# A change to a kernel

A Trainium2 kernel in raw Bass. Each change is traced through the code before it is run; then its result is given, and at the end why.

## The inputs

From the reference program:

~~~python
kernel_name = 'mk_seq_postln_d1_jaxref_r8_812c93'
~~~

The reference program's inputs, by name, type and shape:

~~~text
L0_attn_hidden_states: float32 [4, 256, 256]
L0_attn_W_in: float32 [10304, 256]
L0_attn_conv_w: float32 [6144, 4]
L0_attn_conv_b: float32 [6144]
L0_attn_dt_bias: float32 [64]
L0_attn_A_log: float32 [64]
L0_attn_D: float32 [64]
L0_attn_norm_weight: float32 [4096]
L0_attn_W_out: float32 [256, 4096]
L0_ffn_sim_matrix: float32 [256, 32]
L0_ffn_gates: float32 [32]
L0_ffn_w_q: float32 [32, 64, 256]
L0_ffn_w_k: float32 [32, 64, 256]
L0_ffn_w_v: float32 [32, 64, 256]
L0_ffn_o_weights: float32 [32, 64, 256]
~~~

## The kernel

This version passes the check below. Parts that the changes do not touch are left out, as marked.

~~~python
from contextlib import ExitStack
import concourse.bass as bass
from concourse import mybir
F32 = mybir.dt.float32
F32R = mybir.dt.float32r
BF16 = mybir.dt.bfloat16
ALU = mybir.AluOpType
ACT = mybir.ActivationFunctionType
AX_X = mybir.AxisListType.X
P = 128
BATCH, SEQ, DM = 4, 256, 256
TOK = BATCH * SEQ
NTT = TOK // P
KT = DM // P
HEADS, HD, NSTATE, GROUPS = 64, 64, 128, 8
HG = HEADS // GROUPS
PAIRS = HG // 2
GCH = HG * HD
XT = GCH // P
CONV_T = XT + 2
NT = CONV_T + XT
TAPS = 4
BLK = 3 * P
NPART = 3
HALF = TOK // 2
EPS = 1e-5
EXPERTS, EH = 32, 64
QUART = 4
EHQ = EH // QUART
TOPK = EXPERTS // 2
NEG = -3.4028234663852886e38
CONV_U = 2 * CONV_T
GATE_U = 2 * XT
UNITS = CONV_U + GATE_U
QS = BATCH * PAIRS
BESIDE = [
    [("u", 0), ("x0", 1), ("u", 1)], [("x1", 1), ("u", 2)], [("s", 1), ("u", 3)], [("u", 4)],
    [("x0", 2), ("u", 5)], [("x1", 2), ("u", 6)], [("s", 2), ("u", 7)], [("q", 0), ("oa", 0)],
    [("ob", 0), ("x0", 3)], [("x1", 3), ("u", 8)], [("s", 3), ("u", 9)], [("q", 1), ("oa", 1)],
    [("ob", 1)], [("u", 10)], [("u", 11)], [("q", 2), ("oa", 2)],
]
MISC = ([("x0", 0), ("x1", 0), ("s", 0)]
        + [use for step in BESIDE for use in step if use[0] not in ("u", "ob")] + [("q", 3), ("oa", 3)])
MISCS = len(MISC)
MISC_AT = {use: i for i, use in enumerate(MISC)}
DT_STEPS, CS_STEPS, LN2 = 3, 29, 47
LN1, V_SEQ, V_NORM, V_EXP, V_ROUTE = 19, 28, 29, 46, 50
CONSTS = 15
def kernel_body(nc, xT, x_rows, w_in, w_dt, conv_wb, dt_bias, a_log, d_norm,
                          w_out, sim, gates, w_v, w_o, out):
    with ExitStack() as ctx:
        def sb(name, shape, dt=F32):
            return ctx.enter_context(nc.sbuf_tensor(name, shape, dt))
        def sem(name):
            return ctx.enter_context(nc.semaphore(name))
        cs_l_dram = nc.dram_tensor("cs_l_dram", (BATCH, NPART, HEADS, BLK), BF16, kind="Internal").ap()
        cs_s_dram = nc.dram_tensor("cs_s_dram", (BATCH, NPART, HEADS, SEQ), BF16, kind="Internal").ap()
# ... lines 58 to 65 left out
        cs_l = [sb(f"cs_l{k}", [2 * NPART, HG, BLK], BF16) for k in range(2)]
        cs_s = [sb(f"cs_s{k}", [2 * NPART, HG, SEQ], BF16) for k in range(2)]
        mix = [sb(f"mix{k}", [P, 2, BLK]) for k in range(2)]
        score = [sb(f"score{k}", [P, BLK]) for k in range(2)]
        y = [sb(f"y{k}", [P, XT, SEQ]) for k in range(2)]
        squares = sb("squares", [P, XT, SEQ])
        sq_half = sb("sq_half", [P, 2, SEQ])
        sq_sum = sb("sq_sum", [P, SEQ])
        wo_raw = sb("wo_raw", [P, XT, DM])
        wo_nw = sb("wo_nw", [P, XT, DM])
        acc = sb("acc", [P, NTT, DM])
        res = sb("res", [P, NTT, DM])
        dt_tok = sb("dt_tok", [P, NTT, HEADS])
        ident = sb("ident", [P, P])
        mask = sb("mask", [P, BLK])
        ones = sb("ones", [P, P])
        taps_of = [sb(f"taps{k}", [P, CONV_T, TAPS + 1]) for k in range(2)]
        dnw = [sb(f"dnw{k}", [P, 2, XT]) for k in range(2)]
# ... lines 84 to 104 left out
        def head_rows(t, k, w=TOK):
            return t[0:HEADS, k * TOK:k * TOK + w]
# ... lines 107 to 117 left out
        NB = EHQ * QUART * BATCH
# ... lines 119 to 123 left out
        def bank(name):
            return ctx.enter_context(nc.psum_tensor(name, [P, 512], F32))
        proj = [bank("proj0"), bank("proj1")]
        lmat = ctx.enter_context(nc.psum_tensor("lmat", [P, 2, 512], F32))
# ... lines 128 to 140 left out
        consts = sem("consts")
# ... lines 142 to 149 left out
        proj_ready = sem("proj_ready")
        tap_done = sem("tap_done")
        conv_done = sem("conv_done")
        gate_done = sem("gate_done")
        silu_done = sem("silu_done")
        misc_ready = sem("misc_ready")
        misc_free = sem("misc_free")
        l_ready = sem("l_ready")
        relu_done = sem("relu_done")
        exp_done = sem("exp_done")
        mix_done = sem("mix_done")
        y_ready = sem("y_ready")
        y_free = sem("y_free")
        gated = sem("gated")
        sq_done = sem("sq_done")
# ... lines 165 to 176 left out
        def misc_no(g, kind, b):
            return g * MISCS + MISC_AT[(kind, b)]
        def misc_bank(kind, b):
            return misc[MISC_AT[(kind, b)] % 2]
        def conv_tile(k, j):
            return conv[k][:, j * TOK:(j + 1) * TOK]
        block = ctx.enter_context(nc.Block())
        @block.sync
        def _(sp):
# ... lines 186 to 188 left out
            sp.dma_start(alog[:, :], a_log).then_inc(small_loaded, 16)
            sp.dma_start(w_raw[:, 0:NT * KT * P], w_in[0]).then_inc(w_loaded, 16)
            for k in range(2):
                sp.dma_start(taps_of[k][:, :, :], conv_wb[k]).then_inc(taps_loaded[k], 16)
            sp.dma_start(dnw[0][:, :, :], d_norm[0]).then_inc(dnw_loaded[0], 16)
            sp.dma_start(simw[:, :, :], sim).then_inc(small_loaded, 16)
            sp.dma_start(sig[:, :], gates).then_inc(small_loaded, 16)
# ... lines 196 to 203 left out
            sp.wait_ge(cs_stored, 2 * 16 * BATCH)
            sp.wait_ge(consts, CONSTS)
            def load_cs(g, b):
                h = slice(HG * g, HG * g + HG) if isinstance(g, int) else bass.ds(HG * g, HG)
                sp.dma_start(cs_l[b % 2][0:NPART, :, :], cs_l_dram[b, :, h, :]).then_inc(cs_loaded[b % 2], 16)
                sp.dma_start(cs_s[b % 2][NPART:2 * NPART, :, :], cs_s_dram[b, :, h, :]) \
                    .then_inc(cs_loaded[b % 2], 16)
            load_cs(0, 0)
            load_cs(0, 1)
            def step(g, k, weights, next_group):
                if weights:
                    sp.wait_ge(conv_done, CONV_U * (g + 1))
                    sp.dma_start(taps_of[k][:, :, :], conv_wb[g + 2]).then_inc(taps_loaded[k], 16)
                    sp.wait_ge(w_lo_done, 2 * g + 4)
                    sp.dma_start(w_raw[:, 0:NT * KT * P], w_in[g + 2]).then_inc(w_loaded, 16)
                if next_group:
                    sp.wait_ge(gated, 1 + BATCH * g)
                    sp.dma_start(dnw[1 - k][:, :, :], d_norm[g + 1]).then_inc(dnw_loaded[1 - k], 16)
                    sp.wait_ge(wo_scaled, g + 1)
                    sp.dma_start(wo_raw[:, :, :], w_out[g + 1]).then_inc(wo_loaded, 16)
                for b in range(BATCH):
                    if not next_group and b >= 2:
                        continue
                    sp.wait_ge(l_ready, QS * g + PAIRS * (b + 1))
                    if b < 2:
                        load_cs(g, b + 2)
                    else:
                        load_cs(g + 1, b - 2)
            with sp.Fori(0, (GROUPS - 2) // 2) as i:
                step(2 * i, 0, True, True)
                step(2 * i + 1, 1, True, True)
            step(GROUPS - 2, 0, False, True)
            sp.wait_ge(gated, 1 + BATCH * (GROUPS - 1))
            for q in range(QUART):
                sp.dma_start(wv_sb[32 * q:32 * q + 32], w_v[:, EHQ * q:EHQ * (q + 1), :]).then_inc(experts_loaded, 16)
# ... lines 239 to 248 left out
        def _(pe):
            def unit(n, u):
                j, half = (u // 2, u % 2) if u < CONV_U else \
                    (CONV_T + (u - CONV_U) % XT, (u - CONV_U) // XT)
                if u == 0:
                    pe.wait_ge(w_lo_done, 2 * n + 1)
                if u == CONV_U:
                    pe.wait_ge(w_lo_done, 2 * n + 2)
                if u in (0, 1):
                    if not (isinstance(n, int) and n == 0):
                        pe.wait_ge(gate_done, GATE_U * n - 1 + u)
                elif u < CONV_U + 2:
                    pe.wait_ge(conv_done, CONV_U * n + u - 1)
                else:
                    pe.wait_ge(gate_done, GATE_U * n + u - CONV_U - 1)
                parts = [(w, x, k) for k in range(KT) for w, x in ((w_hi, x_hi), (w_hi, x_lo), (w_lo, x_hi))]
                for i, (w, x, k) in enumerate(parts):
                    mm = pe.matmul(proj[u % 2][:, :], lhsT=w[:, j, k, :],
                                   rhs=x[:, k, half * HALF:(half + 1) * HALF],
                                   start=(i == 0), stop=(i == len(parts) - 1))
                mm.then_inc(proj_ready, 1)
            def misc_wait(g, kind, b):
                pe.wait_ge(misc_free, misc_no(g, kind, b) + 1)
            def turn(g, k, b, c):
                if b == 0 and c == 0:
                    pe.wait_ge(silu_done, 3 * g + 3)
                misc_wait(g, f"x{c}", b)
                for j in range(XT):
                    mm = pe.transpose(misc_bank(f"x{c}", b)[:, j * P:(j + 1) * P],
                                      conv_tile(k, j)[:, b * SEQ + c * P:b * SEQ + (c + 1) * P], ident[:, :])
                mm.then_inc(misc_ready, 1)
            def scores(g, k, b):
                misc_wait(g, "s", b)
                bt, ct = conv_tile(k, XT), conv_tile(k, XT + 1)
                t0 = b * SEQ
                pe.matmul(misc_bank("s", b)[:, 0:SEQ], lhsT=bt[:, t0:t0 + P], rhs=ct[:, t0:t0 + SEQ],
                          start=True, stop=True)
                pe.matmul(misc_bank("s", b)[:, SEQ:BLK], lhsT=bt[:, t0 + P:t0 + SEQ],
                          rhs=ct[:, t0 + P:t0 + SEQ], start=True, stop=True).then_inc(misc_ready, 1)
            def differences(g, q):
                b, p = q // PAIRS, q % PAIRS
                if p == 0:
                    pe.wait_ge(cs_loaded[b % 2], 32 * (2 * g + b // 2 + 1))
                pe.wait_ge(mix_done, QS * g + q + 1)
                for i in range(2):
                    h = 2 * p + i
                    pe.matmul(lmat[:, i, 0:SEQ], lhsT=cs_s[b % 2][:, h, 0:P],
                              rhs=cs_l[b % 2][:, h, 0:SEQ], start=True, stop=True)
                    mm = pe.matmul(lmat[:, i, SEQ:BLK], lhsT=cs_s[b % 2][:, h, P:SEQ],
                                   rhs=cs_l[b % 2][:, h, SEQ:BLK], start=True, stop=True)
                mm.then_inc(l_ready, 1)
            def mixed(g, q):
                b, p = q // PAIRS, q % PAIRS
                pe.wait_ge(mix_done, QS * g + q + 2)
                pe.wait_ge(y_free, QS * g + q + 1)
                yp = yps[q % 2]
                for i in range(2):
                    ch = slice((2 * p + i) * HD, (2 * p + i + 1) * HD)
                    pe.matmul(yp[i * HD:(i + 1) * HD, P:SEQ], lhsT=xdt[b % 2][:, 1, ch],
                              rhs=mix[q % 2][:, i, SEQ:BLK], start=True, stop=False,
                              skip_group_check=True)
                for i in range(2):
                    ch = slice((2 * p + i) * HD, (2 * p + i + 1) * HD)
                    mm = pe.matmul(yp[i * HD:(i + 1) * HD, 0:SEQ], lhsT=xdt[b % 2][:, 0, ch],
                                   rhs=mix[q % 2][:, i, 0:SEQ], start=False, stop=True,
                                   skip_group_check=True)
                mm.then_inc(y_ready, 1)
            def sum_squares(g, b):
                misc_wait(g, "q", b)
                pe.wait_ge(sqsum_done, BATCH * g + b + 1)
                for t in range(2):
                    mm = pe.matmul(misc_bank("q", b)[:, t:t + 1], lhsT=sq_sum[:, t * P:(t + 1) * P],
                                   rhs=ones[:, 0:1], start=True, stop=True)
                mm.then_inc(misc_ready, 1)
            def project_out(g, b, t):
                if t == 0:
                    misc_wait(g, "oa", b)
                    if b == 0:
                        pe.wait_ge(wo_scaled, g + 1)
                for j in range(XT):
                    mm = pe.matmul(misc_bank("oa", b)[:, t * DM:(t + 1) * DM],
                                   lhsT=y[b % 2][:, j, t * P:(t + 1) * P], rhs=wo_nw[:, j, :],
                                   start=(j == 0), stop=(j == XT - 1))
                if t == 1:
                    mm.then_inc(misc_ready, 1)
            def open_group(g, k):
                turn(g, k, 0, 0)
                turn(g, k, 0, 1)
                scores(g, k, 0)
                differences(g, 0)
            def step(g, k, project):
                for q in range(QS):
                    if q >= 1:
                        differences(g, q)
                        mixed(g, q - 1)
                    for what, i in BESIDE[q]:
                        if what == "u":
                            if project:
                                unit(g + 1, i)
                        elif what in ("x0", "x1"):
                            turn(g, k, i, int(what[1]))
                        elif what == "s":
                            scores(g, k, i)
                        elif what == "q":
                            sum_squares(g, i)
                        else:
                            project_out(g, i, ("oa", "ob").index(what))
                if project:
                    unit(g + 1, CONV_U)
                project_out(g, BATCH - 2, 1)
                mixed(g, QS - 1)
                if project:
                    unit(g + 1, CONV_U + 1)
                if project:
                    for u in range(CONV_U + 2, CONV_U + 6):
                        unit(g + 1, u)
                sum_squares(g, BATCH - 1)
                project_out(g, BATCH - 1, 0)
                if project:
                    unit(g + 1, CONV_U + 6)
                project_out(g, BATCH - 1, 1)
                if project:
                    unit(g + 1, CONV_U + 7)
                    open_group(g + 1, 1 - k)
            pe.wait_ge(x_lo_done, 1)
            pe.wait_ge(small_loaded, 16 * 5)
            for half in range(2):
                for k in range(KT):
                    mm = pe.matmul(proj[half][0:HEADS, :], lhsT=wdt[:, k, :],
                                   rhs=x_raw[:, k, half * HALF:(half + 1) * HALF],
                                   start=(k == 0), stop=(k == KT - 1))
                mm.then_inc(dt_ps, 1)
            pe.wait_ge(consts, CONSTS)
            pe.wait_ge(v_step, DT_STEPS)
            for t in range(NTT):
# ... lines 384 to 436 left out
            for b in range(BATCH):
# ... lines 438 to 445 left out
                if b == 1:
                    pe.wait_ge(tail_v, V_ROUTE + 3)
                    for bb in range(BATCH):
                        for k in range(KT):
                            mm = pe.transpose(lmat[0:EH, bb // 2, (bb % 2) * DM + k * P:(bb % 2) * DM + (k + 1) * P],
                                              woT[:, k, :, bb], ident[:, :])
                    mm.then_inc(wo_turned, 1)
            pe.wait_ge(tail_v, V_ROUTE + 4)
            for t in range(NTT):
# ... lines 455 to 458 left out
                pe.matmul(yps[t % 2][:, 0:DM], lhsT=comb[:, b, (t % 2) * P:(t % 2 + 1) * P],
                          rhs=wo_b[:, b, :], start=True, stop=True).then_inc(tail_pe, 1)
        @block.scalar
        def _(act):
            def split_hi(n, part):
                lo, hi = (0, CONV_T) if part == 0 else (CONV_T, NT)
                act.wait_ge(w_loaded, 16 * n + 16)
                if not (isinstance(n, int) and n == 0):
                    act.wait_ge(proj_ready, UNITS * n - (GATE_U if part == 0 else 0))
                act.activation(w_hi[:, lo:hi, :, :].rearrange("p t k c -> p (t k c)"),
                               w_raw[:, lo * KT * P:hi * KT * P], ACT.Copy).then_inc(w_hi_done, 1)
            def first_tap(n, k, u, loads):
                j, half = u // 2, u % 2
                if u == 0 and not (isinstance(n, int) and n < 1):
                    act.wait_ge(gated, 1 + BATCH * (n - 1))
                if u == 0:
                    act.wait_ge(taps_loaded[k], 16 * (loads + 1))
                act.wait_ge(proj_ready, UNITS * n + u + 1)
                act.activation(conv_tile(k, j)[:, half * HALF:(half + 1) * HALF], proj[u % 2][:, :], ACT.Identity,
                               bias=taps_of[k][:, j, TAPS:TAPS + 1],
                               scale=taps_of[k][:, j, TAPS - 1:TAPS]).then_inc(tap_done, 1)
            def silu(n, k, i):
                act.wait_ge(conv_done, CONV_U * n + 4 * (i + 1))
                v = conv[k][:, 2 * i * TOK:2 * (i + 1) * TOK]
                act.activation(v, v, ACT.Silu).then_inc(silu_done, 1)
            def gate_unit(n, u):
                half, j = u // XT, u % XT
                if j == 0:
                    if not (isinstance(n, int) and n == 0):
                        act.wait_ge(gated, 1 + BATCH * (n - 1) + 2 * half + 2)
                    elif half == 0:
                        act.wait_ge(cs_stored, 2 * 16 * BATCH)
                act.wait_ge(proj_ready, UNITS * n + CONV_U + u + 1)
                act.activation(gate[:, j * TOK + half * HALF:j * TOK + (half + 1) * HALF],
                               proj[u % 2][:, :], ACT.Silu).then_inc(gate_done, 1)
            def silus_and_gates(n, k, last):
                gate_unit(n, 0)
                gate_unit(n, 1)
                silu(n, k, 0)
                gate_unit(n, 2)
                gate_unit(n, 3)
                silu(n, k, 1)
                if last is not None:
                    square(*last)
                gate_unit(n, 4)
                gate_unit(n, 5)
                silu(n, k, 2)
                gate_unit(n, 6)
                gate_unit(n, 7)
            def square(g, b):
                act.wait_ge(gated, 1 + BATCH * g + b + 1)
                act.activation(squares[:, :, :], y[b % 2][:, :, :], ACT.Square).then_inc(sq_done, 1)
            def step(turn, k, project, split):
                g = 2 * turn + k
                def first_taps(q):
                    for what, u in BESIDE[q]:
                        if what == "u" and project:
                            first_tap(g + 1, 1 - k, u, turn + k)
                for q in range(QS):
                    b, p = q // PAIRS, q % PAIRS
                    if q >= 1:
                        first_taps(q - 1)
                    act.wait_ge(l_ready, QS * g + q + 1)
                    diag = lmat[:, :, 0:BLK].rearrange("p i (c l) -> p i c l", c=3)[:, :, 0:3:2, :]
                    act.activation(diag, diag, ACT.Relu).then_inc(relu_done, 1)
                    act.wait_ge(relu_done, QS * g + q + 1)
                    act.activation(lmat[:, :, 0:BLK], lmat[:, :, 0:BLK], ACT.Exp, scale=-1.0).then_inc(exp_done, 1)
                    if p == 1 and b >= 1:
                        square(g, b - 1)
                first_taps(QS - 1)
                if split:
                    split_hi(g + 2, 0)
                if project:
                    silus_and_gates(g + 1, 1 - k, (g, BATCH - 1))
                else:
                    square(g, BATCH - 1)
                if split:
                    split_hi(g + 2, 1)
            act.wait_ge(x_loaded, 16)
            act.activation(x_hi[:, :, :], x_raw, ACT.Copy).then_inc(x_hi_done, 1)
            split_hi(0, 0)
# ... lines 540 to 550 left out
            act.activation(sp_abs, sp_abs, ACT.Ln, bias=1.0).then_inc(a_step, 1)
            act.activation(simsq[:, :, :], simw[:, :, :], ACT.Square).then_inc(a_step, 1)
            act.activation(sig[:, :], sig[:, :], ACT.Sigmoid).then_inc(a_step, 1)
            for u in range(CONV_U):
                first_tap(0, 0, u, 0)
            silus_and_gates(0, 0, None)
            split_hi(1, 0)
            split_hi(1, 1)
            with act.Fori(0, (GROUPS - 2) // 2) as i:
                step(i, 0, True, True)
                step(i, 1, True, True)
            step(GROUPS // 2 - 1, 0, True, False)
            step(GROUPS // 2 - 1, 1, False, False)
            for b in range(BATCH):
                act.wait_ge(tail_pe, b + 1)
                act.activation(x1T[:, :, b * SEQ:(b + 1) * SEQ],
                               proj[b % 2][:, :].rearrange("p (k t) -> p k t", k=KT), ACT.Copy).then_inc(tail_a, 1)
            act.wait_ge(tail_v, V_EXP)
            act.activation(small[:, 9, :], small[:, 8, :], ACT.Exp).then_inc(a_step, 1)
# ... lines 570 to 572 left out
            for b in range(BATCH):
                act.wait_ge(tail_pe, 10 + b)
                act.activation(comb[:, b, :], proj[b % 2][0:EH, 0:SEQ], ACT.Copy).then_inc(tail_a, 1)
        @block.vector
        def _(dve):
            steps = [0]
            def chain(ins):
                steps[0] += 1
                ins.then_inc(v_step, 1)
                dve.wait_ge(v_step, steps[0])
            def taps(n, k, u):
                j, half = u // 2, u % 2
                dve.wait_ge(tap_done, CONV_U * n + u + 1)
                src = proj[u % 2][:, :].rearrange("p (b t) -> p b t", t=SEQ)
                dst = conv_tile(k, j)[:, half * HALF:(half + 1) * HALF].rearrange("p (b t) -> p b t", t=SEQ)
                for s in range(1, TAPS):
                    ins = dve.scalar_tensor_tensor(
                        out=dst[:, :, s:SEQ], in0=src[:, :, 0:SEQ - s], scalar=taps_of[k][:, j, TAPS - 1 - s:TAPS - s],
                        in1=dst[:, :, s:SEQ], op0=ALU.mult, op1=ALU.add)
                    if s < TAPS - 1:
                        ins.then_inc(tap_step, 1)
                        dve.wait_ge(tap_step, (TAPS - 2) * (CONV_U * n + u) + s)
                    else:
                        ins.then_inc(conv_done, 1)
            def take_x(g, b, c):
                dve.wait_ge(misc_ready, misc_no(g, f"x{c}", b) + 1)
                src = misc_bank(f"x{c}", b)[:, :].rearrange("p (h c) -> p h c", h=HG)
                h0 = bass.ds(HG * g, HG) if not isinstance(g, int) else slice(HG * g, HG * g + HG)
                dts = dt_tok[:, 2 * b + c, h0].unsqueeze(2).to_broadcast([P, HG, HD])
                dve.tensor_tensor(xdt[b % 2][:, c, :].rearrange("p (h c) -> p h c", h=HG), src, dts,
                                  ALU.mult).then_inc(misc_free, 1)
            def take_score(g, b):
                dve.wait_ge(misc_ready, misc_no(g, "s", b) + 1)
                dve.tensor_tensor(score[b % 2][:, :], misc_bank("s", b)[:, 0:BLK], mask[:, :],
                                  ALU.mult).then_inc(misc_free, 1)
            def mixing(g, q):
                b = q // PAIRS
                if q % PAIRS == 0:
                    dve.wait_ge(misc_free, misc_no(g, "s", b) + 3)
                dve.wait_ge(exp_done, QS * g + q + 1)
                dve.tensor_tensor(mix[q % 2][:, :, :], lmat[:, :, 0:BLK],
                                  score[b % 2][:, :].unsqueeze(1).to_broadcast([P, 2, BLK]),
                                  ALU.mult).then_inc(mix_done, 1)
            def take_y(g, k, q):
                b, p = q // PAIRS, q % PAIRS
                dve.wait_ge(y_ready, QS * g + q + 1)
                ins = dve.scalar_tensor_tensor(
                    out=y[b % 2][:, p, :], in0=conv_tile(k, p)[:, b * SEQ:(b + 1) * SEQ], scalar=dnw[k][:, 0, p:p + 1],
                    in1=yps[q % 2][:, 0:SEQ], op0=ALU.mult, op1=ALU.add)
                ins.then_inc(y_free, 1)
            def take_var(g, b):
                dve.wait_ge(misc_ready, misc_no(g, "q", b) + 1)
                dve.tensor_scalar(var[b % 2][:, :], misc_bank("q", b)[:, 0:2], 1.0 / GCH, EPS,
                                  ALU.mult, ALU.add).then_inc(misc_free, 1)
            def take_out(g, b):
                dve.wait_ge(misc_ready, misc_no(g, "oa", b) + 1)
                dve.wait_ge(rstd_done, BATCH * g + b + 1)
                dve.wait_ge(acc_done, BATCH * g + b + 1)
                for t in range(2):
                    a = acc[:, 2 * b + t, :]
                    ins = dve.scalar_tensor_tensor(out=a, in0=misc_bank("oa", b)[:, t * DM:(t + 1) * DM],
                                                   scalar=rstd[b % 2][:, t:t + 1], in1=a,
                                                   op0=ALU.mult, op1=ALU.add)
                    ins.then_inc(acc_done if t == 0 else misc_free, 1)
            def step(turn, k, project):
                g = 2 * turn + k
                dve.wait_ge(dnw_loaded[k], 16 * (turn + 1))
                def all_taps(q):
                    for what, u in BESIDE[q]:
                        if what == "u" and project:
                            taps(g + 1, 1 - k, u)
                def take(q):
                    for what, b in BESIDE[q]:
                        if what in ("x0", "x1"):
                            take_x(g, b, int(what[1]))
                        elif what == "s":
                            take_score(g, b)
                        elif what == "q":
                            take_var(g, b)
                        elif what == "ob":
                            take_out(g, b)
                for q in range(QS):
                    if q >= 1:
                        all_taps(q - 1)
                    mixing(g, q)
                    if q >= 1:
                        take_y(g, k, q - 1)
                        take(q - 1)
                all_taps(QS - 1)
                take(QS - 1)
                take_y(g, k, QS - 1)
                take_out(g, BATCH - 2)
                take_var(g, BATCH - 1)
                take_out(g, BATCH - 1)
                if project:
                    open_group(g + 1)
            def open_group(g):
                take_x(g, 0, 0)
                take_x(g, 0, 1)
                take_score(g, 0)
            dve.memset(acc[:, :, :], 0.0).then_inc(acc_done, BATCH)
            dve.memset(mean_w[:, :], 1.0 / SEQ).then_inc(misc_free, 2)
            dve.memset(mhalf[:, :], -0.5).then_inc(mix_done, 1)
            dve.memset(top[:, :, :], 0.0).then_inc(y_free, 2)
            dve.wait_ge(a_step, 2)
            dve.wait_ge(small_loaded, 16 * 5)
            for half in range(2):
# ... lines 680 to 683 left out
            chain(dve.tensor_scalar(abar, dt_T, neg_a[:, :], None, ALU.mult))
            dve.wait_ge(consts, CONSTS)
            for t in range(NTT):
                cols = slice(t * P, (t + 1) * P)
# ... lines 688 to 722 left out
            def tail(ins, wait=True):
                tv[0] += 1
                ins.then_inc(tail_v, 1)
                if wait:
                    dve.wait_ge(tail_v, tv[0])
# ... lines 728 to 801 left out
            for t in range(NTT):
                dve.tensor_scalar(x2[:, t, :], x2[:, t, :], bna[:, t, 0:1], lnr[:, t:t + 1],
                                  ALU.subtract, ALU.mult).then_inc(normed, 1)
        @block.gpsimd
        def _(pool):
            def split_lo(n, part):
                lo, hi = (0, CONV_T) if part == 0 else (CONV_T, NT)
                pool.wait_ge(w_hi_done, 2 * n + 1 + part)
                pool.tensor_tensor(w_lo[:, lo:hi, :, :].rearrange("p t k c -> p (t k c)"),
                                   w_raw[:, lo * KT * P:hi * KT * P],
                                   w_hi[:, lo:hi, :, :].rearrange("p t k c -> p (t k c)").bitcast(F32),
                                   ALU.subtract).then_inc(w_lo_done, 1)
            def scale_out_weights(g, k, loads):
                pool.wait_ge(dnw_loaded[k], 16 * (loads + 1))
                pool.wait_ge(wo_loaded, 16 * g + 16)
                pool.tensor_tensor(wo_nw[:, :, :], wo_raw[:, :, :],
                                   dnw[k][:, 1, :].unsqueeze(2).to_broadcast([P, XT, DM]),
                                   ALU.mult).then_inc(wo_scaled, 1)
            def gate_y(g, b):
                pool.wait_ge(y_free, QS * g + PAIRS * (b + 1) + 2)
                if b % 2 == 0:
                    pool.wait_ge(gate_done, GATE_U * g + XT * (b // 2 + 1))
                gv = gate[:, :].rearrange("p (j t) -> p j t", j=XT)[:, :, b * SEQ:(b + 1) * SEQ]
                pool.tensor_tensor(y[b % 2][:, :, :], y[b % 2][:, :, :], gv, ALU.mult).then_inc(gated, 1)
                pool.wait_ge(sq_done, BATCH * g + b + 1)
                pool.tensor_tensor(sq_half[:, :, :], squares[:, 0:2, :], squares[:, 2:4, :], ALU.add) \
                    .then_inc(pool_step, 1)
                pool.wait_ge(pool_step, BATCH * g + b + 1)
                pool.tensor_tensor(sq_sum[:, :], sq_half[:, 0, :], sq_half[:, 1, :], ALU.add).then_inc(sqsum_done, 1)
            def root(g, b):
                pool.wait_ge(misc_free, misc_no(g, "q", b) + 3)
                pool.tensor_tensor(rstd[b % 2][:, :], var[b % 2][:, :], mhalf[:, 0:2], ALU.pow) \
                    .then_inc(rstd_done, 1)
            def step(turn, k, split, next_group):
                g = 2 * turn + k
                for b in range(BATCH):
                    gate_y(g, b)
                    if b == BATCH - 1 and split:
                        split_lo(g + 2, 0)
                    root(g, b)
                if split:
                    split_lo(g + 2, 1)
                if next_group:
                    pool.wait_ge(misc_ready, misc_no(g, "oa", BATCH - 1) + 1)
                    scale_out_weights(g + 1, 1 - k, turn + k)
            pool.memset(ident[:, :], 0.0).then_inc(consts, 1)
            pool.memset(mask[:, :], 1.0).then_inc(consts, 1)
            pool.memset(ones[:, :], 1.0).then_inc(consts, 1)
            pool.memset(quarter[:, :], 0.0).then_inc(consts, 1)
            for k in range(2):
                pool.memset(cs_l[k][:, :, :], 1.0).then_inc(consts, 1)
                pool.memset(cs_s[k][:, :, :], 1.0).then_inc(consts, 1)
            pool.wait_ge(consts, 8)
            pool.affine_select(out=ident[:, :], in_=ident[:, :], compare_op=ALU.not_equal, fill=1.0,
                               base=0, pattern=[[-1, P]], channel_multiplier=1).then_inc(consts, 1)
            for c0 in (0, SEQ):
                pool.affine_select(out=mask[:, c0:c0 + P], in_=mask[:, c0:c0 + P], compare_op=ALU.is_ge, fill=0.0,
                                   base=0, pattern=[[1, P]], channel_multiplier=-1).then_inc(consts, 1)
            for q in range(QUART):
                pool.wait_ge(consts, 11 + q)
                pool.memset(quarter[32 * q:32 * q + 32, q:q + 1], 1.0).then_inc(consts, 1)
            pool.wait_ge(consts, CONSTS)
            pool.wait_ge(x_hi_done, 1)
            pool.tensor_tensor(x_lo[:, :, :], x_raw, x_hi[:, :, :].bitcast(F32), ALU.subtract) \
# ... lines 866 to 869 left out
            scale_out_weights(0, 0, 0)
            pool.memset(small[:, :, :], 0.0).then_inc(gated, 1)
            split_lo(1, 0)
            split_lo(1, 1)
            with pool.Fori(0, (GROUPS - 2) // 2) as i:
                step(i, 0, True, True)
                step(i, 1, True, True)
# ... lines 877 to 887 left out
def kernel(L0_attn_hidden_states, L0_attn_W_in, L0_attn_conv_w, L0_attn_conv_b, L0_attn_dt_bias, L0_attn_A_log,
# ... lines 889 to 897 left out
    def by_group(a, tiles):
        return a.reshape(GROUPS, tiles, P, *a.shape[1:])
    w_all = np.concatenate([by_group(x_w, XT), by_group(b_w, 1), by_group(c_w, 1), by_group(z_w, XT)], axis=1)
    w_all = w_all.reshape(GROUPS, NT, P, KT, P).transpose(0, 4, 1, 3, 2).reshape(GROUPS, P, NT * KT * P)
    taps = np.concatenate([np.asarray(L0_attn_conv_w), np.asarray(L0_attn_conv_b)[:, None]], axis=1)
# ... lines 903 to 905 left out
    arrays = {
# ... lines 907 to 916 left out
        "gates": np.tile(np.asarray(L0_ffn_gates).reshape(1, EXPERTS), (BATCH, 1)),
# ... lines 918 to 922 left out
    for name, a in arrays.items():
        arrays[name] = a = np.ascontiguousarray(a)
        args.append(nc.dram_tensor(name, a.shape, mybir.dt.from_np(a.dtype), kind="ExternalInput").ap())
    out = nc.dram_tensor("out", (BATCH, SEQ, DM), F32, kind="ExternalOutput").ap()
# ... lines 927 to 930 left out
~~~

## The check

Each version is built for the chip and then run in the instruction-level simulator with its race detector on. The run must end, and the outputs must be finite and agree with the reference within bounds. A version can fail by a data race, a semaphore race, a deadlock, NaN or inf, wrong values, a read of memory that it has not written, or a refusal by the build. The simulator fills memory that was never written with NaN and refuses most reads of bytes that still belong to an earlier tile.

## Change 1, to the kernel above

~~~diff
--- before.py
+++ after.py
@@ -34,18 +34,21 @@
 UNITS = CONV_U + GATE_U
 QS = BATCH * PAIRS
 BESIDE = [
-    [("u", 0), ("x0", 1), ("u", 1)], [("x1", 1), ("u", 2)], [("s", 1), ("u", 3)], [("u", 4)],
-    [("x0", 2), ("u", 5)], [("x1", 2), ("u", 6)], [("s", 2), ("u", 7)], [("q", 0), ("oa", 0)],
-    [("ob", 0), ("x0", 3)], [("x1", 3), ("u", 8)], [("s", 3), ("u", 9)], [("q", 1), ("oa", 1)],
-    [("ob", 1)], [("u", 10)], [("u", 11)], [("q", 2), ("oa", 2)],
+    [("x0", 1), ("u", 0)], [("x1", 1), ("u", 1)], [("s", 1), ("u", 2)], [("u", 3)],
+    [("x0", 2), ("u", 4)], [("x1", 2)], [("s", 2), ("u", 5)], [("u", 6), ("q", 0)],
+    [("x0", 3), ("u", 7)], [("x1", 3)], [("s", 3), ("u", 8)], [("oa", 0), ("ob", 0)],
+    [("u", 9), ("q", 1)], [("oa", 1), ("ob", 1)], [("q", 2)], [("oa", 2)],
 ]
+Y_BUF = [0, 1, 2, 0]
+SPLIT_T = 5
+BIG = 1e30
 MISC = ([("x0", 0), ("x1", 0), ("s", 0)]
         + [use for step in BESIDE for use in step if use[0] not in ("u", "ob")] + [("q", 3), ("oa", 3)])
 MISCS = len(MISC)
 MISC_AT = {use: i for i, use in enumerate(MISC)}
 DT_STEPS, CS_STEPS, LN2 = 3, 29, 47
 LN1, V_SEQ, V_NORM, V_EXP, V_ROUTE = 19, 28, 29, 46, 50
-CONSTS = 15
+CONSTS = 14
 def kernel_body(nc, xT, x_rows, w_in, w_dt, conv_wb, dt_bias, a_log, d_norm,
                           w_out, sim, gates, w_v, w_o, out):
     with ExitStack() as ctx:
@@ -67,7 +70,7 @@
         cs_s = [sb(f"cs_s{k}", [2 * NPART, HG, SEQ], BF16) for k in range(2)]
         mix = [sb(f"mix{k}", [P, 2, BLK]) for k in range(2)]
         score = [sb(f"score{k}", [P, BLK]) for k in range(2)]
-        y = [sb(f"y{k}", [P, XT, SEQ]) for k in range(2)]
+        y = [sb(f"y{k}", [P, XT, SEQ]) for k in range(3)]
         squares = sb("squares", [P, XT, SEQ])
         sq_half = sb("sq_half", [P, 2, SEQ])
         sq_sum = sb("sq_sum", [P, SEQ])
@@ -77,7 +80,8 @@
         res = sb("res", [P, NTT, DM])
         dt_tok = sb("dt_tok", [P, NTT, HEADS])
         ident = sb("ident", [P, P])
-        mask = sb("mask", [P, BLK])
+        ident_b = sb("ident_b", [P, P], BF16)
+        above = sb("above", [P, P], BF16)
         ones = sb("ones", [P, P])
         taps_of = [sb(f"taps{k}", [P, CONV_T, TAPS + 1]) for k in range(2)]
         dnw = [sb(f"dnw{k}", [P, 2, XT]) for k in range(2)]
@@ -155,7 +159,6 @@
         misc_ready = sem("misc_ready")
         misc_free = sem("misc_free")
         l_ready = sem("l_ready")
-        relu_done = sem("relu_done")
         exp_done = sem("exp_done")
         mix_done = sem("mix_done")
         y_ready = sem("y_ready")
@@ -178,6 +181,8 @@
             return g * MISCS + MISC_AT[(kind, b)]
         def misc_bank(kind, b):
             return misc[MISC_AT[(kind, b)] % 2]
+        def unit_bank(u):
+            return lmat[:, u - 2 * SPLIT_T, :] if 2 * SPLIT_T <= u < CONV_U else proj[u % 2][:, :]
         def conv_tile(k, j):
             return conv[k][:, j * TOK:(j + 1) * TOK]
         block = ctx.enter_context(nc.Block())
@@ -211,6 +216,14 @@
             load_cs(0, 0)
             load_cs(0, 1)
             def step(g, k, weights, next_group):
+                def turn_cs(b):
+                    if b < 2 or next_group:
+                        sp.wait_ge(l_ready, QS * g + PAIRS * (b + 1))
+                        if b < 2:
+                            load_cs(g, b + 2)
+                        else:
+                            load_cs(g + 1, b - 2)
+                turn_cs(0)
                 if weights:
                     sp.wait_ge(conv_done, CONV_U * (g + 1))
                     sp.dma_start(taps_of[k][:, :, :], conv_wb[g + 2]).then_inc(taps_loaded[k], 16)
@@ -221,14 +234,8 @@
                     sp.dma_start(dnw[1 - k][:, :, :], d_norm[g + 1]).then_inc(dnw_loaded[1 - k], 16)
                     sp.wait_ge(wo_scaled, g + 1)
                     sp.dma_start(wo_raw[:, :, :], w_out[g + 1]).then_inc(wo_loaded, 16)
-                for b in range(BATCH):
-                    if not next_group and b >= 2:
-                        continue
-                    sp.wait_ge(l_ready, QS * g + PAIRS * (b + 1))
-                    if b < 2:
-                        load_cs(g, b + 2)
-                    else:
-                        load_cs(g + 1, b - 2)
+                for b in range(1, BATCH):
+                    turn_cs(b)
             with sp.Fori(0, (GROUPS - 2) // 2) as i:
                 step(2 * i, 0, True, True)
                 step(2 * i + 1, 1, True, True)
@@ -252,18 +259,23 @@
                     (CONV_T + (u - CONV_U) % XT, (u - CONV_U) // XT)
                 if u == 0:
                     pe.wait_ge(w_lo_done, 2 * n + 1)
-                if u == CONV_U:
+                if u == 2 * SPLIT_T:
                     pe.wait_ge(w_lo_done, 2 * n + 2)
                 if u in (0, 1):
                     if not (isinstance(n, int) and n == 0):
                         pe.wait_ge(gate_done, GATE_U * n - 1 + u)
+                elif u < 2 * SPLIT_T:
+                    pe.wait_ge(conv_done, CONV_U * n + u - 1)
+                elif u < CONV_U:
+                    if not (isinstance(n, int) and n == 0):
+                        pe.wait_ge(mix_done, QS * n + 1)
                 elif u < CONV_U + 2:
-                    pe.wait_ge(conv_done, CONV_U * n + u - 1)
+                    pe.wait_ge(conv_done, CONV_U * n + u - CONV_U + 2 * SPLIT_T - 1)
                 else:
                     pe.wait_ge(gate_done, GATE_U * n + u - CONV_U - 1)
                 parts = [(w, x, k) for k in range(KT) for w, x in ((w_hi, x_hi), (w_hi, x_lo), (w_lo, x_hi))]
                 for i, (w, x, k) in enumerate(parts):
-                    mm = pe.matmul(proj[u % 2][:, :], lhsT=w[:, j, k, :],
+                    mm = pe.matmul(unit_bank(u), lhsT=w[:, j, k, :],
                                    rhs=x[:, k, half * HALF:(half + 1) * HALF],
                                    start=(i == 0), stop=(i == len(parts) - 1))
                 mm.then_inc(proj_ready, 1)
@@ -292,10 +304,14 @@
                 pe.wait_ge(mix_done, QS * g + q + 1)
                 for i in range(2):
                     h = 2 * p + i
-                    pe.matmul(lmat[:, i, 0:SEQ], lhsT=cs_s[b % 2][:, h, 0:P],
-                              rhs=cs_l[b % 2][:, h, 0:SEQ], start=True, stop=True)
+                    diag = lmat[:, i, 0:BLK].rearrange("p (c l) -> p c l", c=3)[:, 0:3:2, :]
+                    pe.matmul(diag, lhsT=ident_b[:, :], rhs=above[:, :].unsqueeze(1).to_broadcast([P, 2, P]),
+                              start=True, stop=False, skip_group_check=True)
+                    pe.matmul(lmat[:, i, 0:SEQ], lhsT=cs_s[b % 2][:, h, 0:P], rhs=cs_l[b % 2][:, h, 0:SEQ],
+                              start=False, stop=False, skip_group_check=True)
                     mm = pe.matmul(lmat[:, i, SEQ:BLK], lhsT=cs_s[b % 2][:, h, P:SEQ],
-                                   rhs=cs_l[b % 2][:, h, SEQ:BLK], start=True, stop=True)
+                                   rhs=cs_l[b % 2][:, h, SEQ:BLK], start=False, stop=True,
+                                   skip_group_check=True)
                 mm.then_inc(l_ready, 1)
             def mixed(g, q):
                 b, p = q // PAIRS, q % PAIRS
@@ -327,7 +343,7 @@
                         pe.wait_ge(wo_scaled, g + 1)
                 for j in range(XT):
                     mm = pe.matmul(misc_bank("oa", b)[:, t * DM:(t + 1) * DM],
-                                   lhsT=y[b % 2][:, j, t * P:(t + 1) * P], rhs=wo_nw[:, j, :],
+                                   lhsT=y[Y_BUF[b]][:, j, t * P:(t + 1) * P], rhs=wo_nw[:, j, :],
                                    start=(j == 0), stop=(j == XT - 1))
                 if t == 1:
                     mm.then_inc(misc_ready, 1)
@@ -353,22 +369,20 @@
                             sum_squares(g, i)
                         else:
                             project_out(g, i, ("oa", "ob").index(what))
-                if project:
-                    unit(g + 1, CONV_U)
+                def units(first, count):
+                    if project:
+                        for u in range(first, first + count):
+                            unit(g + 1, u)
                 project_out(g, BATCH - 2, 1)
                 mixed(g, QS - 1)
+                units(2 * SPLIT_T, 6)
+                sum_squares(g, BATCH - 1)
+                units(2 * SPLIT_T + 6, 1)
+                project_out(g, BATCH - 1, 0)
+                units(2 * SPLIT_T + 7, 1)
+                project_out(g, BATCH - 1, 1)
+                units(2 * SPLIT_T + 8, 2)
                 if project:
-                    unit(g + 1, CONV_U + 1)
-                if project:
-                    for u in range(CONV_U + 2, CONV_U + 6):
-                        unit(g + 1, u)
-                sum_squares(g, BATCH - 1)
-                project_out(g, BATCH - 1, 0)
-                if project:
-                    unit(g + 1, CONV_U + 6)
-                project_out(g, BATCH - 1, 1)
-                if project:
-                    unit(g + 1, CONV_U + 7)
                     open_group(g + 1, 1 - k)
             pe.wait_ge(x_lo_done, 1)
             pe.wait_ge(small_loaded, 16 * 5)
@@ -461,10 +475,10 @@
         @block.scalar
         def _(act):
             def split_hi(n, part):
-                lo, hi = (0, CONV_T) if part == 0 else (CONV_T, NT)
+                lo, hi = (0, SPLIT_T) if part == 0 else (SPLIT_T, NT)
                 act.wait_ge(w_loaded, 16 * n + 16)
                 if not (isinstance(n, int) and n == 0):
-                    act.wait_ge(proj_ready, UNITS * n - (GATE_U if part == 0 else 0))
+                    act.wait_ge(proj_ready, UNITS * n - (UNITS - 2 * SPLIT_T if part == 0 else 0))
                 act.activation(w_hi[:, lo:hi, :, :].rearrange("p t k c -> p (t k c)"),
                                w_raw[:, lo * KT * P:hi * KT * P], ACT.Copy).then_inc(w_hi_done, 1)
             def first_tap(n, k, u, loads):
@@ -474,7 +488,7 @@
                 if u == 0:
                     act.wait_ge(taps_loaded[k], 16 * (loads + 1))
                 act.wait_ge(proj_ready, UNITS * n + u + 1)
-                act.activation(conv_tile(k, j)[:, half * HALF:(half + 1) * HALF], proj[u % 2][:, :], ACT.Identity,
+                act.activation(conv_tile(k, j)[:, half * HALF:(half + 1) * HALF], unit_bank(u), ACT.Identity,
                                bias=taps_of[k][:, j, TAPS:TAPS + 1],
                                scale=taps_of[k][:, j, TAPS - 1:TAPS]).then_inc(tap_done, 1)
             def silu(n, k, i):
@@ -507,7 +521,7 @@
                 gate_unit(n, 7)
             def square(g, b):
                 act.wait_ge(gated, 1 + BATCH * g + b + 1)
-                act.activation(squares[:, :, :], y[b % 2][:, :, :], ACT.Square).then_inc(sq_done, 1)
+                act.activation(squares[:, :, :], y[Y_BUF[b]][:, :, :], ACT.Square).then_inc(sq_done, 1)
             def step(turn, k, project, split):
                 g = 2 * turn + k
                 def first_taps(q):
@@ -519,21 +533,20 @@
                     if q >= 1:
                         first_taps(q - 1)
                     act.wait_ge(l_ready, QS * g + q + 1)
-                    diag = lmat[:, :, 0:BLK].rearrange("p i (c l) -> p i c l", c=3)[:, :, 0:3:2, :]
-                    act.activation(diag, diag, ACT.Relu).then_inc(relu_done, 1)
-                    act.wait_ge(relu_done, QS * g + q + 1)
                     act.activation(lmat[:, :, 0:BLK], lmat[:, :, 0:BLK], ACT.Exp, scale=-1.0).then_inc(exp_done, 1)
                     if p == 1 and b >= 1:
                         square(g, b - 1)
+                    if q == 5 and project:
+                        split_hi(g + 1, 1)
+                    if q == 14 and split:
+                        split_hi(g + 2, 0)
                 first_taps(QS - 1)
-                if split:
-                    split_hi(g + 2, 0)
                 if project:
+                    for u in range(2 * SPLIT_T, CONV_U):
+                        first_tap(g + 1, 1 - k, u, turn + k)
                     silus_and_gates(g + 1, 1 - k, (g, BATCH - 1))
                 else:
                     square(g, BATCH - 1)
-                if split:
-                    split_hi(g + 2, 1)
             act.wait_ge(x_loaded, 16)
             act.activation(x_hi[:, :, :], x_raw, ACT.Copy).then_inc(x_hi_done, 1)
             split_hi(0, 0)
@@ -555,7 +568,6 @@
                 first_tap(0, 0, u, 0)
             silus_and_gates(0, 0, None)
             split_hi(1, 0)
-            split_hi(1, 1)
             with act.Fori(0, (GROUPS - 2) // 2) as i:
                 step(i, 0, True, True)
                 step(i, 1, True, True)
@@ -583,7 +595,7 @@
             def taps(n, k, u):
                 j, half = u // 2, u % 2
                 dve.wait_ge(tap_done, CONV_U * n + u + 1)
-                src = proj[u % 2][:, :].rearrange("p (b t) -> p b t", t=SEQ)
+                src = unit_bank(u).rearrange("p (b t) -> p b t", t=SEQ)
                 dst = conv_tile(k, j)[:, half * HALF:(half + 1) * HALF].rearrange("p (b t) -> p b t", t=SEQ)
                 for s in range(1, TAPS):
                     ins = dve.scalar_tensor_tensor(
@@ -603,8 +615,7 @@
                                   ALU.mult).then_inc(misc_free, 1)
             def take_score(g, b):
                 dve.wait_ge(misc_ready, misc_no(g, "s", b) + 1)
-                dve.tensor_tensor(score[b % 2][:, :], misc_bank("s", b)[:, 0:BLK], mask[:, :],
-                                  ALU.mult).then_inc(misc_free, 1)
+                dve.tensor_copy(score[b % 2][:, :], misc_bank("s", b)[:, 0:BLK]).then_inc(misc_free, 1)
             def mixing(g, q):
                 b = q // PAIRS
                 if q % PAIRS == 0:
@@ -617,7 +628,7 @@
                 b, p = q // PAIRS, q % PAIRS
                 dve.wait_ge(y_ready, QS * g + q + 1)
                 ins = dve.scalar_tensor_tensor(
-                    out=y[b % 2][:, p, :], in0=conv_tile(k, p)[:, b * SEQ:(b + 1) * SEQ], scalar=dnw[k][:, 0, p:p + 1],
+                    out=y[Y_BUF[b]][:, p, :], in0=conv_tile(k, p)[:, b * SEQ:(b + 1) * SEQ], scalar=dnw[k][:, 0, p:p + 1],
                     in1=yps[q % 2][:, 0:SEQ], op0=ALU.mult, op1=ALU.add)
                 ins.then_inc(y_free, 1)
             def take_var(g, b):
@@ -652,15 +663,17 @@
                         elif what == "ob":
                             take_out(g, b)
                 for q in range(QS):
-                    if q >= 1:
-                        all_taps(q - 1)
                     mixing(g, q)
                     if q >= 1:
                         take_y(g, k, q - 1)
                         take(q - 1)
+                        all_taps(q - 1)
                 all_taps(QS - 1)
                 take(QS - 1)
                 take_y(g, k, QS - 1)
+                if project:
+                    for u in range(2 * SPLIT_T, CONV_U):
+                        taps(g + 1, 1 - k, u)
                 take_out(g, BATCH - 2)
                 take_var(g, BATCH - 1)
                 take_out(g, BATCH - 1)
@@ -673,6 +686,8 @@
             dve.memset(acc[:, :, :], 0.0).then_inc(acc_done, BATCH)
             dve.memset(mean_w[:, :], 1.0 / SEQ).then_inc(misc_free, 2)
             dve.memset(mhalf[:, :], -0.5).then_inc(mix_done, 1)
+            dve.wait_ge(consts, CONSTS)
+            dve.tensor_copy(ident_b[:, :], ident[:, :])
             dve.memset(top[:, :, :], 0.0).then_inc(y_free, 2)
             dve.wait_ge(a_step, 2)
             dve.wait_ge(small_loaded, 16 * 5)
@@ -805,7 +820,7 @@
         @block.gpsimd
         def _(pool):
             def split_lo(n, part):
-                lo, hi = (0, CONV_T) if part == 0 else (CONV_T, NT)
+                lo, hi = (0, SPLIT_T) if part == 0 else (SPLIT_T, NT)
                 pool.wait_ge(w_hi_done, 2 * n + 1 + part)
                 pool.tensor_tensor(w_lo[:, lo:hi, :, :].rearrange("p t k c -> p (t k c)"),
                                    w_raw[:, lo * KT * P:hi * KT * P],
@@ -822,7 +837,7 @@
                 if b % 2 == 0:
                     pool.wait_ge(gate_done, GATE_U * g + XT * (b // 2 + 1))
                 gv = gate[:, :].rearrange("p (j t) -> p j t", j=XT)[:, :, b * SEQ:(b + 1) * SEQ]
-                pool.tensor_tensor(y[b % 2][:, :, :], y[b % 2][:, :, :], gv, ALU.mult).then_inc(gated, 1)
+                pool.tensor_tensor(y[Y_BUF[b]][:, :, :], y[Y_BUF[b]][:, :, :], gv, ALU.mult).then_inc(gated, 1)
                 pool.wait_ge(sq_done, BATCH * g + b + 1)
                 pool.tensor_tensor(sq_half[:, :, :], squares[:, 0:2, :], squares[:, 2:4, :], ALU.add) \
                     .then_inc(pool_step, 1)
@@ -836,16 +851,16 @@
                 g = 2 * turn + k
                 for b in range(BATCH):
                     gate_y(g, b)
-                    if b == BATCH - 1 and split:
+                    if b == 0 and not (k == 1 and not next_group):
+                        split_lo(g + 1, 1)
+                    root(g, b)
+                    if b == BATCH - 2 and split:
                         split_lo(g + 2, 0)
-                    root(g, b)
-                if split:
-                    split_lo(g + 2, 1)
                 if next_group:
                     pool.wait_ge(misc_ready, misc_no(g, "oa", BATCH - 1) + 1)
                     scale_out_weights(g + 1, 1 - k, turn + k)
             pool.memset(ident[:, :], 0.0).then_inc(consts, 1)
-            pool.memset(mask[:, :], 1.0).then_inc(consts, 1)
+            pool.memset(above[:, :], BIG).then_inc(consts, 1)
             pool.memset(ones[:, :], 1.0).then_inc(consts, 1)
             pool.memset(quarter[:, :], 0.0).then_inc(consts, 1)
             for k in range(2):
@@ -854,11 +869,10 @@
             pool.wait_ge(consts, 8)
             pool.affine_select(out=ident[:, :], in_=ident[:, :], compare_op=ALU.not_equal, fill=1.0,
                                base=0, pattern=[[-1, P]], channel_multiplier=1).then_inc(consts, 1)
-            for c0 in (0, SEQ):
-                pool.affine_select(out=mask[:, c0:c0 + P], in_=mask[:, c0:c0 + P], compare_op=ALU.is_ge, fill=0.0,
-                                   base=0, pattern=[[1, P]], channel_multiplier=-1).then_inc(consts, 1)
+            pool.affine_select(out=above[:, :], in_=above[:, :], compare_op=ALU.is_gt, fill=0.0,
+                               base=0, pattern=[[-1, P]], channel_multiplier=1).then_inc(consts, 1)
             for q in range(QUART):
-                pool.wait_ge(consts, 11 + q)
+                pool.wait_ge(consts, 10 + q)
                 pool.memset(quarter[32 * q:32 * q + 32, q:q + 1], 1.0).then_inc(consts, 1)
             pool.wait_ge(consts, CONSTS)
             pool.wait_ge(x_hi_done, 1)
@@ -870,7 +884,6 @@
             scale_out_weights(0, 0, 0)
             pool.memset(small[:, :, :], 0.0).then_inc(gated, 1)
             split_lo(1, 0)
-            split_lo(1, 1)
             with pool.Fori(0, (GROUPS - 2) // 2) as i:
                 step(i, 0, True, True)
                 step(i, 1, True, True)
~~~

### Trace

**Step 1, the hunks in order.**
- `BESIDE` is reordered: units 0 to 9 only, `oa`/`ob` moved. `MISC` order and bank parity follow. `Y_BUF`, `SPLIT_T = 5` and `BIG` are new, and `CONSTS` becomes 14.
- `y` gets three buffers. `mask` goes; `ident_b` and `above` (bf16, [128,128]) come.
- `relu_done` goes. `unit_bank` puts units 10 and 11 in the two `lmat` banks.
- SP: `turn_cs(0)` moves ahead of the weight loads.
- PE `unit`: waits change. `differences` opens each bank with an `ident_b` x `above` matmul. The group end is reordered.
- ACT: weight split at tile 5, `split_hi` moved to q=5 and q=14, Relu removed, first taps 10 and 11 after the loop.
- DVE: `take_score` is a copy, taps come after `take`, and `ident_b` is copied.
- Pool: `split_lo` moved, and one `affine_select` replaces two.

**Step 2, constants.** Pool increments `consts` 4+4=8, then `ident` 9, `above` 10, four `quarter` writes 14. The waits `10 + q` and `CONSTS = 14` match. `above` keeps 1e30 where partition > column and fills 0 elsewhere; the old mask kept column >= partition, so the complement is right. SP, DVE and PE all wait on 14.

**Step 3, who orders `ident_b`?** `dve.tensor_copy(ident_b...)` has no increment. `differences(0,0)` waits `mix_done` 1, which was raised before the copy, so that wait gives nothing. PE's earlier `pe.wait_ge(v_step, DT_STEPS)` needs later DVE instructions. The Trainium skill calls VectorE's queue strict FIFO. `v_step` comes well after the copy, so the order holds. DVE waits only on Pool constants there, which need nothing from DVE in the printed lines.

**Step 4, bits in `lmat`.** Each `lmat[:, i, :]` is one 2 KiB bank. The diagonal matmul with `start=True` clears the bank's bits and writes columns 0:128 and 256:384. The second matmul, `start=False` on 0:256, adds on 0:128 and overwrites 128:256, whose bits are clear. The third adds on 256:384. That is what the Trainium skill states for `first_mm`, bank by bank. Zero times finite 1e30 is 0, so valid entries keep their difference; masked ones become about 1e30, and exp(-1e30)=0. Times a finite score this is 0, with no inf. Operands are bf16 on both sides, and the output has 256 fp32 columns.

**Step 5, the misc order.** New numbering: x0,x1,s of b=0 (0-2), b=1 (3-5), b=2 (6-8), q0 9, x0/x1/s of b=3 10-12, oa0 13, q1 14, oa1 15, q2 16, oa2 17, q3 18, oa3 19; `MISCS` stays 20. PE issues that order: step 7 q0, 8-10 b=3, 11 both halves of oa0, 12 q1, 13 oa1, 14 q2, 15 plus end oa2, q3, oa3. DVE takes: `take(11)` oa0, `take(12)` q1, `take(13)` oa1, `take(14)` q2, then oa2, q3, oa3. The orders agree. Each use waits for the free of number no-2: oa1 at step 13 needs oa0, taken in DVE trip 12; q2 at 14 needs q1, trip 13; oa2 at 15 needs oa1, trip 14. Each is reachable.

**Step 6, does the loop deadlock?** DVE trip q does `mixing(q)`, `take_y(q-1)`, `take(q-1)`, taps. A unit at step s waits on taps of u-2, done in DVE trip (step of u-2)+1. Steps of u0..u9 are 0,1,2,3,4,6,7,8,10,12, so that trip is never past s. `mixed(q-1)` precedes the beside work at step q, so `take_y` is fed. `sum_squares(2)` at 14 needs `gate_y(2)` behind `root(1)`, which needs `take_var(1)` in trip 13; that trip needs only PE step 13 work. ACT's `square(2)` comes after its exp(13), so nothing cycles.

**Step 7, weights.** At q=5 `split_hi(g+1,1)` waits `proj_ready` 20(g+1), all units of g: old `w_hi`/`w_lo` tiles 5-9 are done. Pool's `split_lo(g+1,1)` follows, raising `w_lo_done` to 2g+4 (g=0: 4). SP then loads `w_raw` for g+2. At q=14 `split_hi(g+2,0)` waits 20(g+1)+10, units 0-9 of g+1; unit 9 is at PE step 12. `w_hi_done` 2g+5 lets `split_lo(g+2,0)` run. Trips g=0, 3 and 5 fit; g=6 splits only (7,1); g=7 nothing. SP's early `turn_cs(0)` needs only `l_ready` 16g+4.

**Step 8, units 10 and 11 in `lmat`.** They wait `mix_done` 16n+1, which covers `mixing(g,15)`. Can `differences(g+1,0)` overwrite them early, since its own `mix_done` wait is already met? It follows `turn`, which waits `silu_done` 3g+6; `silu(n,k,2)` waits `conv_done` 12n+12, which includes taps 11. Closed there. Unit 12 waits 12n+9, covering unit 8 in `proj[0]`; unit 13 waits 12n+10, covering unit 9. For n=0 no `lmat` wait stands; prologue uses of it are partly left out.

**Step 9, `y` and reductions.** Batch 3 reuses `y[0]`. `take_y(12)` is in trip 13; `take_out(0)` in trip 12 waited for oa0, hence for both projections. `sq_sum` for b=1 needs `square(1)` at q=9, whose `l_ready` follows step 7's read. For b=2 it needs q=13, after step 12; for b=3, `take_y(15)`, after step 14. `root(2)` waits for misc 16, past oa0, so `rstd[0]` is free.

**Step 10, group end.** ACT does taps 10 and 11, gates 0-3 from units 12-15, then `square(3)`. That needs `gate_y(3)`, behind `split_lo(g+2,0)` already released at q=14, and `take_y(15)`, which DVE does before taps 10. q3, unit 16, oa3's first half, unit 17 and gates 4-5 then follow without a cycle.

**Step 11, space and hidden lines.** SBUF grows by 4096+512-1536 = 3072 bytes per partition; the total cannot be formed. Tail aliases and any other use of `mask` are left out.

**Step 12, forecast.** No fault was found. The riskiest access is the units' use of `lmat` against the next group's differences, closed by `pe.wait_ge(silu_done, 3 * g + 3)`. Residual doubt lies in the unincremented `ident_b` copy and the unprinted prologue. The version is expected to pass.

Verdict before the run: it passes the check (chance of passing: 82 in 100).

### Result

The version passed the check.

## Why change 1 passed

A near version deadlocked:

~~~text
DeadlockException: Deadlock detected!
simulate(): machine quiescent with 9 timeline(s) still parked — deadlock:
  Core 0: PL waits for DVE, DVE waits for ACT, ACT waits for PE, PE waits for SP, SP waits for PL.
  The program has branches, so an instruction said to be still to come may never run.
  Core 0: PL is stuck at I-4854 (TensorTensor, kernel.py:846): misc_free (Sem129) is 11 and must be >= 12. DVE I-3480 (TensorTensor, kernel.py:612) adds 1 on each pass of its loop, and DVE is stuck in that loop at I-3656; 76 more instructions would add to it.
[cut]
~~~

From that version to this one:

~~~diff
--- before.py
+++ after.py
@@ -217,4 +217,12 @@
             load_cs(0, 1)
             def step(g, k, weights, next_group):
+                def turn_cs(b):
+                    if b < 2 or next_group:
+                        sp.wait_ge(l_ready, QS * g + PAIRS * (b + 1))
+                        if b < 2:
+                            load_cs(g, b + 2)
+                        else:
+                            load_cs(g + 1, b - 2)
+                turn_cs(0)
                 if weights:
                     sp.wait_ge(conv_done, CONV_U * (g + 1))
@@ -227,12 +235,6 @@
                     sp.wait_ge(wo_scaled, g + 1)
                     sp.dma_start(wo_raw[:, :, :], w_out[g + 1]).then_inc(wo_loaded, 16)
-                for b in range(BATCH):
-                    if not next_group and b >= 2:
-                        continue
-                    sp.wait_ge(l_ready, QS * g + PAIRS * (b + 1))
-                    if b < 2:
-                        load_cs(g, b + 2)
-                    else:
-                        load_cs(g + 1, b - 2)
+                for b in range(1, BATCH):
+                    turn_cs(b)
             with sp.Fori(0, (GROUPS - 2) // 2) as i:
                 step(2 * i, 0, True, True)
@@ -850,7 +852,7 @@
                 for b in range(BATCH):
                     gate_y(g, b)
-                    root(g, b)
                     if b == 0 and not (k == 1 and not next_group):
                         split_lo(g + 1, 1)
+                    root(g, b)
                     if b == BATCH - 2 and split:
                         split_lo(g + 2, 0)
~~~

The easiest place to break was the weight hand-over between SP and Pool. SP's `sp.wait_ge(w_lo_done, 2 * g + 4)` needs `split_lo(g + 1, 1)`, which this change moves into the Pool step.

In the near version Pool ran `root(g, 0)` before that split, and in each step SP issued every `load_cs` only after its weight waits; only `load_cs(0, 0)` and `load_cs(0, 1)` came before them. The message has Pool needing `misc_free` 12 and holding 11. For g=0 that is `misc_no(g, "q", b) + 3` = 9 + 3, which fits root of batch 0. The missing increment is `take_var(0, 0)`, in `take(7)`, which DVE reaches in trip 8 after `mixing(g, 8)`. That needs exp 8, hence `differences(g, 8)`, whose `cs_loaded` wait needs `load_cs(0, 2)`. SP held that load behind `w_lo_done` 4. The code thus matches each link: PL, DVE, ACT, PE, SP, PL. Which wait each of the others stands at is likely, since the ids are not tied to lines in full.

Here `turn_cs(0)` issues the batch-2 load on `l_ready` 16g+4 alone, before the weight waits, and `split_lo(g + 1, 1)` precedes `root(g, 0)`. By the code either edit cuts this cycle; each alone was not run. The split itself needs ACT at q=5, before trip 8. The rule comes from the code: waits on one queue block everything behind them.

The trace in hindsight. The forecast was right, but no step closed the SP–Pool cycle that the near version hit. Step 7 noted "`turn_cs(0)` needs only `l_ready` 16g+4" without tying it to `differences(g, 8)` or `root(g, 0)`.

Step 6 is false at "that trip needs only PE step 13 work": `mixing(g, 13)` also waits for ACT's exp 13, and PE reaches step 13 only after SP's `load_cs(g, 3)`, used from q=12.

Steps 3, 8 and 11 left the prologue, tail and space total open. The pass settles them for the build and the simulator only; the `ident_b` order on a chip was not run.

To carry over. When a split or a load moves between queues, follow each wait ahead of it on its own queue to what releases it, through every engine, and check that the chain does not return to work queued behind that wait.
